# Pairwise bilinear kernel: semaphore counts started from zero, with the first pair of batch tiles peeled out of each engine's loop

A Trainium2 kernel in raw Bass, reviewed for correctness before it was run.

## The reference

~~~python
import numpy as np
import jax
import jax.numpy as jnp
def _softmax(x, axis=-1):
    return jax.nn.softmax(x, axis=axis)
def _gelu(x):
    return jax.nn.gelu(x, approximate=True)
def _silu(x):
    return jax.nn.silu(x)
def _sigmoid(x):
    return jax.nn.sigmoid(x)
def _layernorm(x, axis=-1, eps=1e-05):
    m = jnp.mean(x, axis=axis, keepdims=True)
    v = jnp.var(x, axis=axis, keepdims=True)
    return (x - m) / jnp.sqrt(v + eps)
def _scatter_add(tgt, idx, src, axis=0):
    return tgt.at[idx].add(src)
def _segment_sum(src, seg, n):
    return jax.ops.segment_sum(src, seg, n)
kernel_name = 'mk_rec_standalone_d1_rec_r8_047562'
def setup_inputs(seed: int=0):
    np.random.seed(seed)
    _w = jnp.asarray
    def _rec_inputs():
        import jax
        import jax.numpy as jnp
        _rk = jax.random.key(seed)
        r_x = -0.000521161 + 1.00038 * jax.random.normal(jax.random.fold_in(_rk, 1), (2048, 26, 32), jnp.float32)
        return r_x
    r_x = _rec_inputs()
    def _L0_rec_setup():
        import jax, jax.numpy as jnp
        import numpy as np
        FIELD_SIZE = 26
        EMBED_DIM = 32
        _I, _J = np.triu_indices(FIELD_SIZE, k=1)
        NUM_PAIRS = _I.shape[0]
        key = jax.random.key(seed)
        k1, k2, k3 = jax.random.split(key, 3)
        B = 512
        x = jax.random.normal(k1, (B, FIELD_SIZE, EMBED_DIM), dtype=jnp.float32)
        W = jax.random.normal(k2, (NUM_PAIRS, EMBED_DIM, EMBED_DIM), dtype=jnp.float32) * (1.0 / np.sqrt(EMBED_DIM))
        b = jax.random.normal(k3, (NUM_PAIRS, EMBED_DIM), dtype=jnp.float32) * 0.01
        return {'x': x, 'W': W, 'b': b}
    _L0_rec_all = _L0_rec_setup()
    _L0_rec_in = {k: v for k, v in _L0_rec_all.items() if k in ('W', 'b')}
    del _L0_rec_all
    return {'r_x': r_x, 'L0_rec_W': _L0_rec_in['W'], 'L0_rec_b': _L0_rec_in['b']}
def reference(r_x, L0_rec_W, L0_rec_b):
    import jax
    import jax.numpy as jnp
    def _L0_rec_ref(x, W, b):
        import jax, jax.numpy as jnp
        import numpy as np
        FIELD_SIZE = 26
        EMBED_DIM = 32
        _I, _J = np.triu_indices(FIELD_SIZE, k=1)
        NUM_PAIRS = _I.shape[0]
        i_idx = jnp.asarray(_I)
        j_idx = jnp.asarray(_J)
        v_i = x[:, i_idx, :]
        v_j = x[:, j_idx, :]
        t = jnp.einsum('bpd,ped->bpe', v_i, W) + b[None, :, :]
        return t * v_j
    y = _L0_rec_ref(r_x, L0_rec_W, L0_rec_b)
    return y
_drawn_inputs = setup_inputs
def setup_inputs(seed=0):
    import zlib
    import numpy as np
    out = dict(_drawn_inputs(seed))
    spreads = {}
    factors = {'L0_rec_b': 5.587}
    for name, (base, spread) in spreads.items():
        noise = np.random.default_rng([zlib.crc32(name.encode()), seed]).standard_normal(out[name].shape)
        drawn = base * np.exp(spread * noise) if base else spread * noise
        out[name] = jnp.asarray(drawn.astype(out[name].dtype))
    for name, factor in factors.items():
        out[name] = (out[name] * factor).astype(out[name].dtype)
    return out
~~~

## The kernel before

This version gave wrong values:

~~~text
output 0 (2048, 325, 32): relative error 1.389e+00 (under 2e-2 is asked for); farthest at (1367, 49, 15): -13.123177528381348 for 9.506848335266113
~~~

~~~python
import concourse.bass as bass
from concourse import mybir
from contextlib import ExitStack
def pairwise_bilinear_kernel(nc: bass.Bass, x: bass.AP, W: bass.AP, b: bass.AP, out: bass.AP):
    fp32 = mybir.dt.float32
    bf16 = mybir.dt.bfloat16
    ALU = mybir.AluOpType
    ACT = mybir.ActivationFunctionType
    P = 128
    BATCH, F, D = x.shape
    PAIRS = F * (F - 1) // 2
    TILES = BATCH // P
    COLS = PAIRS * D
    ROWG = P // D
    XG = (F + ROWG - 1) // ROWG
    BANK = 512
    SLOTS = 4
    def npairs(i):
        return F - 1 - i
    x_col = [min(g * P, F * D - P) for g in range(XG)]
    row_group = [(i * D - x_col[i // ROWG]) // D for i in range(F)]
    first_pair = [sum(npairs(k) for k in range(i)) for i in range(F)]
    w_first = [sum(npairs(k) for k in range(i) if row_group[k] == row_group[i]) for i in range(F)]
    W_BLOCKS = max(w_first[i] + npairs(i) for i in range(F))
    VEC, GPS, TRN = "v", "g", "t"
    UNITS = [((i,), GPS if i in (3, 7, 11, 15) else VEC) for i in range(18)]
    UNITS.insert(12, ((), TRN))
    UNITS += [((18, 22), GPS), ((19, 23), VEC), ((20,), VEC), ((21,), VEC), ((24,), VEC)]
    assert len(UNITS) % SLOTS == 0
    NU = len(UNITS)
    vec_upto = [sum(o == VEC for _, o in UNITS[:u + 1]) for u in range(NU)]
    gps_upto = [sum(o == GPS for _, o in UNITS[:u + 1]) for u in range(NU)]
    mm_upto = [sum(o != TRN for _, o in UNITS[:u + 1]) for u in range(NU)]
    NV, NG, NM = vec_upto[-1], gps_upto[-1], mm_upto[-1]
    TU = UNITS.index(((), TRN))
    GC = 2
    CHUNKS = [(0, 4), (4, 8), (8, 14), (14, F - 1)]
    NC = len(CHUNKS)
    chunk_of = {i: c for c, (lo, hi) in enumerate(CHUNKS) for i in range(lo, hi)}
    def last_unit(c):
        return max(u for u, (fields, _) in enumerate(UNITS) if any(chunk_of[i] == c for i in fields))
    x_rows = x.rearrange("(t p) f d -> t p (f d)", p=P)
    out_rows = out.rearrange("(t p) c e -> t p (c e)", p=P)
    BR = 104
    assert COLS % BR == 0
    BC = COLS // BR
    b_flat = b.rearrange("c e -> (c e)")
    parts_dram = nc.dram_tensor("bias_parts", [3, COLS], bf16, kind="Internal").ap()
    ctx = ExitStack()
    with ctx:
        def sb(name, shape, dt):
            return ctx.enter_context(nc.sbuf_tensor(name, shape, dt))
        def sem(name):
            return ctx.enter_context(nc.semaphore(name))
        x_sb = [sb(f"x_sb{h}", [P, F * D], fp32) for h in range(2)]
        xT = [sb(f"xT{h}", [P, XG * P], fp32) for h in range(2)]
        out_sb = [sb(f"out_sb{h}", [P, COLS], fp32) for h in range(2)]
        t_sb = [sb(f"t_sb{n}", [P, 2 * BANK], fp32) for n in range(2)]
        W_sb = sb("W_sb", [P, W_BLOCKS * D], fp32)
        bias_rows = sb("bias_rows", [P, COLS], bf16)
        ones = sb("ones", [P, P], bf16)
        ident = sb("ident", [P, P], fp32)
        b_sb = sb("b_sb", [BR, BC], fp32)
        b_rest = sb("b_rest", [BR, BC], fp32)
        b_parts = sb("b_parts", [BR, 3, BC], bf16)
        slot = [ctx.enter_context(nc.psum_tensor(f"slot{s}", [P, 2 * BANK], fp32)) for s in range(SLOTS)]
        x_in = [sem(f"x_in{h}") for h in range(2)]
        w_in = [sem(f"w_in{g}") for g in range(XG)]
        b_in = sem("b_in")
        b_split = sem("b_split")
        parts_out = sem("parts_out")
        bias_in = sem("bias_in")
        ones_set = sem("ones_set")
        ident_set = sem("ident_set")
        x_turned = sem("x_turned")
        xT_ready = sem("xT_ready")
        mm_done = sem("mm_done")
        vec_done = sem("vec_done")
        act_done = sem("act_done")
        gps_done = sem("gps_done")
        stored = [[sem(f"stored{h}_{c}") for c in range(NC)] for h in range(2)]
        block = ctx.enter_context(nc.Block())
        def over_tiles(eng, tile_steps):
            with eng.Fori(0, TILES // 2 - 1) as k:
                for h in range(2):
                    tile_steps(k * 2 + h, k, h, True)
            for h in range(2):
                tile_steps(TILES - 2 + h, TILES // 2 - 1, h, h == 0)
        @block.sync
        def _(sp):
            sp.dma_start(b_sb[:, :], b_flat.rearrange("(r c) -> r c", r=BR)).then_inc(b_in, 16)
            for h in range(2):
                sp.dma_start(x_sb[h][:, :], x_rows[h, :, :]).then_inc(x_in[h], 16)
            sp.wait_ge(b_split, 4)
            sp.dma_start(parts_dram.rearrange("k (r c) -> r k c", r=BR), b_parts[:, :, :]).then_inc(parts_out, 16)
            sp.wait_ge(parts_out, 16)
            for q in range(ROWG):
                sp.dma_start(bias_rows[D * q:D * q + 3, :], parts_dram[:, :]).then_inc(bias_in, 16)
            def store(k, h):
                t = 2 * k + h
                ends = [last_unit(c) for c in range(NC)]
                steps = [(t * P * COLS + first_pair[lo] * D, (t + 1) * NV + vec_upto[u], t * NG + GC + gps_upto[u])
                         for (lo, _), u in zip(CHUNKS, ends)]
                if not isinstance(k, int):
                    for at, vec, gps in steps:
                        for value in (at * 4, vec, gps):
                            sp.compute_val(value)
                for c, (lo, hi) in enumerate(CHUNKS):
                    a, z = first_pair[lo] * D, first_pair[hi] * D
                    at, vec, gps = steps[c]
                    sp.wait_ge(vec_done, vec)
                    sp.wait_ge(gps_done, gps)
                    sp.dma_start(bass.AP(out.tensor, at, [[COLS, P], [1, z - a]]),
                                 out_sb[h][:, a:z]).then_inc(stored[h][c], 16)
            def next_load(t, h):
                sp.dma_start(x_sb[h][:, :], x_rows[t + 2, :, :]).then_inc(x_in[h], 16)
            with sp.Fori(0, TILES // 2 - 1) as k:
                for h in range(2):
                    store(k, h)
                    next_load(k * 2 + h, h)
            for h in range(2):
                store(TILES // 2 - 1, h)
            for h in range(2):
                for c in range(NC):
                    sp.wait_ge(stored[h][c], 16 * (TILES // 2))
        @block.gpsimd
        def _(pool):
            nc.gpsimd.memset(ident[:, :], 0.0).then_inc(ident_set, 1)
            pool.wait_ge(ident_set, 1)
            nc.gpsimd.affine_select(out=ident[:, :], in_=ident[:, :], compare_op=ALU.not_equal, fill=1.0,
                                    base=0, pattern=[[-1, P]], channel_multiplier=1).then_inc(ident_set, 1)
            pool.sem_inc(gps_done, GC)
            def tile_steps(t, k, h, more):
                pool.wait_ge(x_in[h], k * 16 + 16)
                for c in range(NC):
                    pool.wait_ge(stored[h][c], k * 16)
                for u, (fields, owner) in enumerate(UNITS):
                    if owner != GPS:
                        continue
                    n = gps_upto[u] - 1
                    pool.wait_ge(act_done, t * NG + NG + gps_upto[u])
                    at = 0
                    for i in fields:
                        w = npairs(i) * D
                        a = first_pair[i] * D
                        last = nc.gpsimd.tensor_tensor(out_sb[h][:, a:a + w], t_sb[(h * NG + n) % 2][:, at:at + w],
                                                       x_sb[h][:, (i + 1) * D:F * D], ALU.mult)
                        at += w
                    last.then_inc(gps_done, 1)
            over_tiles(pool, tile_steps)
        @block.scalar
        def _(act):
            for i in range(F - 1):
                q, a, n = row_group[i], w_first[i] * D, npairs(i)
                p0 = first_pair[i]
                act.dma_start(W_sb[D * q:D * q + D, a:a + n * D].rearrange("d (c e) -> d c e", e=D),
                              W[p0:p0 + n, :, :].rearrange("c d e -> d c e")).then_inc(w_in[i // ROWG], 16)
            act.sem_inc(act_done, NG)
            def turn_out(h, tile):
                act.wait_ge(x_turned, tile + 1)
                nc.scalar.activation(xT[h][:, :], slot[TU % SLOTS][:, 0:XG * P], ACT.Copy).then_inc(xT_ready, 1)
            turn_out(0, 0)
            def tile_steps(t, k, h, more):
                for u, (fields, owner) in enumerate(UNITS):
                    if owner == TRN and more:
                        turn_out(1 - h, t + 1)
                    if owner == GPS:
                        n = gps_upto[u] - 1
                        w = sum(npairs(i) for i in fields) * D
                        act.wait_ge(mm_done, t * NM + mm_upto[u])
                        act.wait_ge(gps_done, t * NG + n + 1)
                        nc.scalar.activation(t_sb[(h * NG + n) % 2][:, 0:w], slot[u % SLOTS][:, 0:w],
                                             ACT.Copy).then_inc(act_done, 1)
            over_tiles(act, tile_steps)
        @block.vector
        def _(dve):
            nc.vector.memset(ones[:, :], 1.0).then_inc(ones_set, 1)
            dve.wait_ge(b_in, 16)
            nc.vector.tensor_copy(b_parts[:, 0, :], b_sb[:, :]).then_inc(b_split, 1)
            dve.wait_ge(b_split, 1)
            nc.vector.tensor_tensor(b_rest[:, :], b_sb[:, :], b_parts[:, 0, :], ALU.subtract).then_inc(b_split, 1)
            dve.wait_ge(b_split, 2)
            nc.vector.tensor_copy(b_parts[:, 1, :], b_rest[:, :]).then_inc(b_split, 1)
            dve.wait_ge(b_split, 3)
            nc.vector.tensor_tensor(b_parts[:, 2, :], b_rest[:, :], b_parts[:, 1, :], ALU.subtract).then_inc(b_split, 1)
            dve.sem_inc(vec_done, NV)
            def tile_steps(t, k, h, more):
                dve.wait_ge(x_in[h], k * 16 + 16)
                free = set()
                for u, (fields, owner) in enumerate(UNITS):
                    if owner != VEC:
                        continue
                    dve.wait_ge(mm_done, t * NM + mm_upto[u])
                    at = 0
                    for i in fields:
                        if chunk_of[i] not in free:
                            free.add(chunk_of[i])
                            dve.wait_ge(stored[h][chunk_of[i]], k * 16)
                        w = npairs(i) * D
                        a = first_pair[i] * D
                        last = nc.vector.tensor_tensor(out_sb[h][:, a:a + w], slot[u % SLOTS][:, at:at + w],
                                                       x_sb[h][:, (i + 1) * D:F * D], ALU.mult)
                        at += w
                    last.then_inc(vec_done, 1)
            over_tiles(dve, tile_steps)
        @block.tensor
        def _(pe):
            def turn_x(s, h):
                for g in range(XG):
                    last = nc.tensor.transpose(slot[s][:, g * P:(g + 1) * P], x_sb[h][:, x_col[g]:x_col[g] + P],
                                               ident[:, :])
                last.then_inc(x_turned, 1)
            pe.wait_ge(ident_set, 2)
            pe.wait_ge(x_in[0], 16)
            turn_x(TU % SLOTS, 0)
            pe.wait_ge(ones_set, 1)
            pe.wait_ge(bias_in, 16 * ROWG)
            def tile_steps(t, k, h, more):
                pe.wait_ge(xT_ready, t + 1)
                for u, (fields, owner) in enumerate(UNITS):
                    v = (u - SLOTS) % NU
                    same = int(u >= SLOTS)
                    if UNITS[v][1] == VEC:
                        pe.wait_ge(vec_done, (t + same) * NV + vec_upto[v])
                    elif UNITS[v][1] == GPS:
                        pe.wait_ge(act_done, (t + same) * NG + gps_upto[v])
                    elif more:
                        pe.wait_ge(xT_ready, t + 1 + same)
                    if owner == TRN:
                        if more:
                            pe.wait_ge(x_in[1 - h], k * 16 + 16 + 16 * h)
                            turn_x(u % SLOTS, 1 - h)
                        continue
                    at = 0
                    for i in fields:
                        q = row_group[i]
                        rows = slice(D * q, D * q + D)
                        bias = slice(D * q, D * q + 3)
                        pe.wait_ge(w_in[i // ROWG], 16 * min(ROWG, F - 1 - i // ROWG * ROWG))
                        done = 0
                        w = npairs(i) * D
                        while done < w:
                            m = min(w - done, BANK - at % BANK)
                            ps = slot[u % SLOTS][:, at:at + m]
                            a = first_pair[i] * D + done
                            nc.tensor.matmul(ps, ones[bias, :], bias_rows[bias, a:a + m], start=True, stop=False)
                            a = w_first[i] * D + done
                            g = i // ROWG
                            last = nc.tensor.matmul(ps, xT[h][rows, g * P:(g + 1) * P], W_sb[rows, a:a + m],
                                                    start=False, stop=True)
                            done += m
                            at += m
                    last.then_inc(mm_done, 1)
            over_tiles(pe, tile_steps)
_INS = ['r_x', 'L0_rec_W', 'L0_rec_b']
def kernel(**inputs):
    import numpy as _np
    import concourse.bacc as _bacc
    from concourse import mybir as _mybir
    from concourse.bass_utils import run_bass_kernel_spmd as _run
    nc = _bacc.Bacc("TRN2", target_bir_lowering=False, num_devices=1)
    arrays, args = {}, []
    for name in _INS:
        a = _np.ascontiguousarray(inputs[name])
        arrays[f"in_{name}_dram"] = a
        args.append(nc.dram_tensor(f"in_{name}_dram", a.shape, _mybir.dt.from_np(a.dtype), kind="ExternalInput").ap())
    batch, _, dim = inputs['r_x'].shape
    shape = (batch, inputs['L0_rec_W'].shape[0], dim)
    out = nc.dram_tensor("out_0_dram", shape, _mybir.dt.float32, kind="ExternalOutput").ap()
    pairwise_bilinear_kernel(nc, *args, out)
    r = _run(nc, [arrays], core_ids=[0])
    return r.results[0]["out_0_dram"]
~~~

## The change

The kernel computes, for each of 325 field pairs, the bilinear map of field i plus a bias, times field j. It works on 16 batch tiles spread over PE, ACT, DVE, Pool and SP with hand-placed semaphores. This version drops the initial credits on `vec_done`, `act_done` and `gps_done`, so each semaphore counts only finished work. The first two tiles are peeled ahead of `Fori(1, TILES // 2 - 1)`, and `later()` leaves out waits that have no earlier tile to wait for. The weight waits are kept only for tile 0, since PE needs them once.

~~~diff
--- before.py
+++ after.py
@@ -32,9 +32,8 @@
     gps_upto = [sum(o == GPS for _, o in UNITS[:u + 1]) for u in range(NU)]
     mm_upto = [sum(o != TRN for _, o in UNITS[:u + 1]) for u in range(NU)]
     NV, NG, NM = vec_upto[-1], gps_upto[-1], mm_upto[-1]
     TU = UNITS.index(((), TRN))
-    GC = 2
     CHUNKS = [(0, 4), (4, 8), (8, 14), (14, F - 1)]
     NC = len(CHUNKS)
     chunk_of = {i: c for c, (lo, hi) in enumerate(CHUNKS) for i in range(lo, hi)}
     def last_unit(c):
@@ -79,10 +78,14 @@
         act_done = sem("act_done")
         gps_done = sem("gps_done")
         stored = [[sem(f"stored{h}_{c}") for c in range(NC)] for h in range(2)]
         block = ctx.enter_context(nc.Block())
+        def later(n):
+            return not isinstance(n, int) or n > 0
         def over_tiles(eng, tile_steps):
-            with eng.Fori(0, TILES // 2 - 1) as k:
+            for h in range(2):
+                tile_steps(h, 0, h, True)
+            with eng.Fori(1, TILES // 2 - 1) as k:
                 for h in range(2):
                     tile_steps(k * 2 + h, k, h, True)
             for h in range(2):
                 tile_steps(TILES - 2 + h, TILES // 2 - 1, h, h == 0)
@@ -98,9 +101,9 @@
                 sp.dma_start(bias_rows[D * q:D * q + 3, :], parts_dram[:, :]).then_inc(bias_in, 16)
             def store(k, h):
                 t = 2 * k + h
                 ends = [last_unit(c) for c in range(NC)]
-                steps = [(t * P * COLS + first_pair[lo] * D, (t + 1) * NV + vec_upto[u], t * NG + GC + gps_upto[u])
+                steps = [(t * P * COLS + first_pair[lo] * D, t * NV + vec_upto[u], t * NG + gps_upto[u])
                          for (lo, _), u in zip(CHUNKS, ends)]
                 if not isinstance(k, int):
                     for at, vec, gps in steps:
                         for value in (at * 4, vec, gps):
@@ -113,9 +116,12 @@
                     sp.dma_start(bass.AP(out.tensor, at, [[COLS, P], [1, z - a]]),
                                  out_sb[h][:, a:z]).then_inc(stored[h][c], 16)
             def next_load(t, h):
                 sp.dma_start(x_sb[h][:, :], x_rows[t + 2, :, :]).then_inc(x_in[h], 16)
-            with sp.Fori(0, TILES // 2 - 1) as k:
+            for h in range(2):
+                store(0, h)
+                next_load(h, h)
+            with sp.Fori(1, TILES // 2 - 1) as k:
                 for h in range(2):
                     store(k, h)
                     next_load(k * 2 + h, h)
             for h in range(2):
@@ -128,18 +134,18 @@
             nc.gpsimd.memset(ident[:, :], 0.0).then_inc(ident_set, 1)
             pool.wait_ge(ident_set, 1)
             nc.gpsimd.affine_select(out=ident[:, :], in_=ident[:, :], compare_op=ALU.not_equal, fill=1.0,
                                     base=0, pattern=[[-1, P]], channel_multiplier=1).then_inc(ident_set, 1)
-            pool.sem_inc(gps_done, GC)
             def tile_steps(t, k, h, more):
                 pool.wait_ge(x_in[h], k * 16 + 16)
-                for c in range(NC):
-                    pool.wait_ge(stored[h][c], k * 16)
+                if later(k):
+                    for c in range(NC):
+                        pool.wait_ge(stored[h][c], k * 16)
                 for u, (fields, owner) in enumerate(UNITS):
                     if owner != GPS:
                         continue
                     n = gps_upto[u] - 1
-                    pool.wait_ge(act_done, t * NG + NG + gps_upto[u])
+                    pool.wait_ge(act_done, t * NG + gps_upto[u])
                     at = 0
                     for i in fields:
                         w = npairs(i) * D
                         a = first_pair[i] * D
@@ -154,9 +160,8 @@
                 q, a, n = row_group[i], w_first[i] * D, npairs(i)
                 p0 = first_pair[i]
                 act.dma_start(W_sb[D * q:D * q + D, a:a + n * D].rearrange("d (c e) -> d c e", e=D),
                               W[p0:p0 + n, :, :].rearrange("c d e -> d c e")).then_inc(w_in[i // ROWG], 16)
-            act.sem_inc(act_done, NG)
             def turn_out(h, tile):
                 act.wait_ge(x_turned, tile + 1)
                 nc.scalar.activation(xT[h][:, :], slot[TU % SLOTS][:, 0:XG * P], ACT.Copy).then_inc(xT_ready, 1)
             turn_out(0, 0)
@@ -167,9 +172,10 @@
                     if owner == GPS:
                         n = gps_upto[u] - 1
                         w = sum(npairs(i) for i in fields) * D
                         act.wait_ge(mm_done, t * NM + mm_upto[u])
-                        act.wait_ge(gps_done, t * NG + n + 1)
+                        if later(t) or n >= 2:
+                            act.wait_ge(gps_done, t * NG + n - 1)
                         nc.scalar.activation(t_sb[(h * NG + n) % 2][:, 0:w], slot[u % SLOTS][:, 0:w],
                                              ACT.Copy).then_inc(act_done, 1)
             over_tiles(act, tile_steps)
         @block.vector
@@ -182,9 +188,8 @@
             dve.wait_ge(b_split, 2)
             nc.vector.tensor_copy(b_parts[:, 1, :], b_rest[:, :]).then_inc(b_split, 1)
             dve.wait_ge(b_split, 3)
             nc.vector.tensor_tensor(b_parts[:, 2, :], b_rest[:, :], b_parts[:, 1, :], ALU.subtract).then_inc(b_split, 1)
-            dve.sem_inc(vec_done, NV)
             def tile_steps(t, k, h, more):
                 dve.wait_ge(x_in[h], k * 16 + 16)
                 free = set()
                 for u, (fields, owner) in enumerate(UNITS):
@@ -192,9 +197,9 @@
                         continue
                     dve.wait_ge(mm_done, t * NM + mm_upto[u])
                     at = 0
                     for i in fields:
-                        if chunk_of[i] not in free:
+                        if later(k) and chunk_of[i] not in free:
                             free.add(chunk_of[i])
                             dve.wait_ge(stored[h][chunk_of[i]], k * 16)
                         w = npairs(i) * D
                         a = first_pair[i] * D
@@ -218,15 +223,16 @@
             def tile_steps(t, k, h, more):
                 pe.wait_ge(xT_ready, t + 1)
                 for u, (fields, owner) in enumerate(UNITS):
                     v = (u - SLOTS) % NU
-                    same = int(u >= SLOTS)
-                    if UNITS[v][1] == VEC:
-                        pe.wait_ge(vec_done, (t + same) * NV + vec_upto[v])
-                    elif UNITS[v][1] == GPS:
-                        pe.wait_ge(act_done, (t + same) * NG + gps_upto[v])
-                    elif more:
-                        pe.wait_ge(xT_ready, t + 1 + same)
+                    tv = t if u >= SLOTS else t - 1
+                    if u >= SLOTS or later(t):
+                        if UNITS[v][1] == VEC:
+                            pe.wait_ge(vec_done, tv * NV + vec_upto[v])
+                        elif UNITS[v][1] == GPS:
+                            pe.wait_ge(act_done, tv * NG + gps_upto[v])
+                        elif more:
+                            pe.wait_ge(xT_ready, tv + 2)
                     if owner == TRN:
                         if more:
                             pe.wait_ge(x_in[1 - h], k * 16 + 16 + 16 * h)
                             turn_x(u % SLOTS, 1 - h)
@@ -235,9 +241,10 @@
                     for i in fields:
                         q = row_group[i]
                         rows = slice(D * q, D * q + D)
                         bias = slice(D * q, D * q + 3)
-                        pe.wait_ge(w_in[i // ROWG], 16 * min(ROWG, F - 1 - i // ROWG * ROWG))
+                        if not later(t):
+                            pe.wait_ge(w_in[i // ROWG], 16 * min(ROWG, F - 1 - i // ROWG * ROWG))
                         done = 0
                         w = npairs(i) * D
                         while done < w:
                             m = min(w - done, BANK - at % BANK)
~~~

## The check

The check is the build for the chip, then a run in the instruction-level simulator with its race detector on. The run must end, and the outputs must be finite and agree with the reference within bounds. The ways it can end:

A. it passes
B. a data race: two accesses to the same memory (SBUF, PSUM or DRAM) that nothing orders, a PSUM bank conflict among them
C. a semaphore race: a wait that different increments can meet, or an increment or clear that is not ordered with a wait and can change what the wait sees
D. deadlock or hang: instructions wait on each other for ever, whether the build finds the cycle, the simulator stops, or the run times out
E. NaN or inf turns up in an output or on the way
F. wrong values: finite, but they differ from the reference by more than the check allows
G. a read of memory that was never written or still holds another tile's data, or an access out of bounds
H. the build refuses the kernel: no space, an operand or instruction that the hardware rules do not allow, or a check of the builder such as low-precision accumulation
I. the chip stops the program with an error

## The review, before the run

**Constants.** There are 24 units per tile, with NV = 18, NG = 5 and NM = 23. TRN is unit 12 and uses slot 0. The tiles run 0–1 peeled, 2–13 in the loop (k = 1..6) and 14–15 in the tail, which makes 16 on every engine. SP loads x tiles 0–1 up front, 2–3 in the peel and 4–15 in the loop.

**PSUM slots.** PE reuses a slot after unit `v = (u - SLOTS) % NU`.
- For u ≥ 4 it waits on this tile's count, for example u=4 on `vec_done` ≥ 18t+1 and u=7 on `act_done` ≥ 5t+1.
- For u < 4 and t ≥ 1 it waits on (t-1)·18 + `vec_upto[v]`. At k=1, u=0 this is 33, so it is positive and exact.
- At t=0 the skipped waits concern fresh slots, except slot 0. There `pe.wait_ge(xT_ready, t + 1)` covers ACT's read of the first transposes.
- u=16 waits for `xT_ready` ≥ t+2, the value after this tile's `turn_out`. On the last tile there is no transpose, and u=12 has already waited for unit 8.
- Each slot owns two banks, so no two engines share a bank out of order.

**t_sb.** For global index N = 5t+n, ACT needs N-1 finished Pool operations. `act.wait_ge(gps_done, t * NG + n - 1)` gives exactly that. Only N=0 and N=1 skip it, and both buffers are fresh then. The parity `(h * NG + n) % 2` matches N % 2 because 10k is even.

**out_sb and stores.** DVE and Pool wait for `stored[h][c]` ≥ 16k from k=1 on; k=0 has no earlier store. Store waits for the four chunks are `vec_done` 18t + 3, 6, 11, 18 and `gps_done` 5t + 1, 2, 3, 5. These are the true last units of each chunk. The final wait is 128 for eight stores each.

**x_sb and xT.** The next load follows the last chunk's store, which needs every DVE and Pool operation of the tile. Those follow PE's transposes through `mm_done`. ACT's overwrite of `xT[1-h]` follows `x_turned`, which PE raises after the earlier tile's matmuls.

**Weights and semaphores.** At t=0 PE waits for all seven `w_in` semaphores at full totals (64, and 16 for g=6). Later reads follow in PE's own order. `vec_done`, `act_done`, `gps_done`, `mm_done` and `xT_ready` each have one incrementing engine. DMA semaphores are either waited at full totals or not incremented again until earlier waiters have passed. No wait cycle appears: every wait points to earlier work.

**Build.** The new forms are `t - 1` and `n - 1` on loop values, positive for k ≥ 1. SBUF use is about 140 KB per partition.

**Numerics: the least trusted place.** The reference is `'bpd,ped->bpe'`, so W is indexed [pair, e, d] and the contraction runs over its last axis. The kernel loads `W[p0:p0 + n, :, :].rearrange("c d e -> d c e")`, which puts W's middle axis on the partitions. The Trainium skill's "TensorE: Matmul & The Clock Gate" says a matmul computes lhsT.T @ rhs, so the partition axis is the one summed. `matmul(ps, xT[h][rows, ...], W_sb[rows, a:a + m])` therefore yields Σ_d x[d]·W[p,d,e], the transpose of what is wanted. Both axes are 32, so no shape check objects.

The size agrees with the earlier failure. Only the d = e term is shared, so the squared error is about 2·31/32 = 1.9375. The reference's square is about 1 + 0.0559² = 1.003. The ratio's root is about 1.390, and the earlier run reported 1.389. That leaves little room for any other source of that error.

The diff does not touch this load. The old credit scheme was arithmetically equivalent to the new counts, so rewriting it cannot alter the values. The same error of about 1.39 should return.

**Chances.** A 2%, B 2%, C 2%, D 1%, E 0.5%, F 90%, G 0.5%, H 2%, I 0%.
Forecast: F

## The result

The version gave wrong values.

~~~text
output 0 (2048, 325, 32): relative error 1.389e+00 (under 2e-2 is asked for); farthest at (1367, 49, 15): -13.123177528381348 for 9.506848335266113
~~~

## The repair

A later version passed the same check. Against the failing version:

~~~diff
--- before.py
+++ after.py
@@ -56,6 +56,7 @@
         out_sb = [sb(f"out_sb{h}", [P, COLS], fp32) for h in range(2)]
         t_sb = [sb(f"t_sb{n}", [P, 2 * BANK], fp32) for n in range(2)]
         W_sb = sb("W_sb", [P, W_BLOCKS * D], fp32)
+        W_raw = sb("W_raw", [P, W_BLOCKS * D], fp32)
         bias_rows = sb("bias_rows", [P, COLS], bf16)
         ones = sb("ones", [P, P], bf16)
         ident = sb("ident", [P, P], fp32)
@@ -64,7 +65,8 @@
         b_parts = sb("b_parts", [BR, 3, BC], bf16)
         slot = [ctx.enter_context(nc.psum_tensor(f"slot{s}", [P, 2 * BANK], fp32)) for s in range(SLOTS)]
         x_in = [sem(f"x_in{h}") for h in range(2)]
-        w_in = [sem(f"w_in{g}") for g in range(XG)]
+        w_in = sem("w_in")
+        w_turned = sem("w_turned")
         b_in = sem("b_in")
         b_split = sem("b_split")
         parts_out = sem("parts_out")
@@ -159,8 +161,8 @@
             for i in range(F - 1):
                 q, a, n = row_group[i], w_first[i] * D, npairs(i)
                 p0 = first_pair[i]
-                act.dma_start(W_sb[D * q:D * q + D, a:a + n * D].rearrange("d (c e) -> d c e", e=D),
-                              W[p0:p0 + n, :, :].rearrange("c d e -> d c e")).then_inc(w_in[i // ROWG], 16)
+                act.dma_start(W_raw[D * q:D * q + D, a:a + n * D].rearrange("e (c d) -> e c d", d=D),
+                              W[p0:p0 + n, :, :].rearrange("c e d -> e c d")).then_inc(w_in, 16)
             def turn_out(h, tile):
                 act.wait_ge(x_turned, tile + 1)
                 nc.scalar.activation(xT[h][:, :], slot[TU % SLOTS][:, 0:XG * P], ACT.Copy).then_inc(xT_ready, 1)
@@ -189,6 +191,11 @@
             nc.vector.tensor_copy(b_parts[:, 1, :], b_rest[:, :]).then_inc(b_split, 1)
             dve.wait_ge(b_split, 3)
             nc.vector.tensor_tensor(b_parts[:, 2, :], b_rest[:, :], b_parts[:, 1, :], ALU.subtract).then_inc(b_split, 1)
+            dve.wait_ge(w_in, 16 * (F - 1))
+            for q in range(ROWG):
+                n = max(w_first[i] + npairs(i) for i in range(F - 1) if row_group[i] == q) * D
+                rows = slice(D * q, D * q + D)
+                nc.vector.transpose(W_sb[rows, 0:n], W_raw[rows, 0:n]).then_inc(w_turned, 1)
             def tile_steps(t, k, h, more):
                 dve.wait_ge(x_in[h], k * 16 + 16)
                 free = set()
@@ -219,6 +226,7 @@
             pe.wait_ge(x_in[0], 16)
             turn_x(TU % SLOTS, 0)
             pe.wait_ge(ones_set, 1)
+            pe.wait_ge(w_turned, ROWG)
             pe.wait_ge(bias_in, 16 * ROWG)
             def tile_steps(t, k, h, more):
                 pe.wait_ge(xT_ready, t + 1)
@@ -242,8 +250,6 @@
                         q = row_group[i]
                         rows = slice(D * q, D * q + D)
                         bias = slice(D * q, D * q + 3)
-                        if not later(t):
-                            pe.wait_ge(w_in[i // ROWG], 16 * min(ROWG, F - 1 - i // ROWG * ROWG))
                         done = 0
                         w = npairs(i) * D
                         while done < w:
~~~

## Which parts matter

Each of these was run through the same check:

- only the part of the repair at lines 59 to 59 (from `bias_rows = sb("bias_rows", [P, COLS], bf16)`) of the failing version: gave wrong values, as before
- only the part of the repair at lines 245 to 246 (from `if not later(t):`) of the failing version: failed with a data race ("RaceCondition: Single-core race (core 0) / READ(W_sb) without proper synchronization with prior op WRITE(W_sb) that updates w_in0 to 16, but this READ only waited on w_in0 >= 0. The prior op is SDMA packets on HWDGE queue of Activation (qActDynamicHW) engines 0,1,2,3,4,5,6,7,8,9,10,11,12,13,14,15 (#0 on engine 0). / Prior Instruction I-381 : ACT DMACopy out=[dt.float32@W_sb_set:[[2880, 32], [32, 25], [1, 32]]] in=[dt.float32@in_L0_rec_W_dram_set:[[32, 32], [1024, 25], [1, 32]]] queue=qActDynamicHW mode=Copy oob_is_err=True cce_op=AluOpType.bypass single_")
- the repair without its part at lines 192 to 192 (from `def tile_steps(t, k, h, more):`) of the failing version: deadlocked ("DeadlockException: Deadlock detected! / simulate(): machine quiescent with 25 timeline(s) still parked — deadlock: /   core 0 I-254: parked on SemWait { wait: SyncWait { sync_type: semaphore, id: 114, ant_name: Some("act_done"), wait_mode: sem_ge_imm, wait_value: Some(1), wait_reg: None }, receive_overhead_ns: 35 }")
- the repair without its part at lines 222 to 222 (from `pe.wait_ge(bias_in, 16 * ROWG)`) of the failing version: read memory that it had not written, or went out of bounds ("RuntimeError: Attempt to read data for sbuf tensor W_sb (id: 14) accessed memory that's uninitialized")

## Why

**The fault.** The reference computes `t = jnp.einsum('bpd,ped->bpe', v_i, W)`, so W is indexed [pair, e, d] and the sum runs over its last axis. The kernel loads it with `W[p0:p0 + n, :, :].rearrange("c d e -> d c e")`. The names in that string are only labels. The load puts W's middle axis on the partitions and its last axis along the free dimension.

PE then runs `nc.tensor.matmul(ps, xT[h][rows, g * P:(g + 1) * P], W_sb[rows, a:a + m], ...)`, which sums over partitions. Output column e receives Σ_d x[d]·W[p, d, e], where Σ_d x[d]·W[p, e, d] is wanted. Both axes have size 32, so every shape agrees and nothing is refused.

**The size of the error.** Only the d = e term is common to the two sums. The other 31 differ by two independent weights, each of variance 1/32. The squared difference is about 2·31/32 = 1.9375 times x and v_j factors that cancel. The reference's square is about 1 + 0.0559² = 1.003. The root of the ratio is about 1.390, against 1.389 in the message.

**The change has nothing to do with it.** The message is the same before and after, to the last digit of the farthest element. The semaphore rewrite altered no value that the message shows, and the load lies outside it. Pair 49 is the first pair of field 2; that position has no special meaning for this fault.

**What cures it.** The new load, `W[p0:p0 + n, :, :].rearrange("c e d -> e c d")` into `W_raw`, moves the same bytes to the same layout as before; only the labels are now correct. The cure is the step that follows, `nc.vector.transpose(W_sb[rows, 0:n], W_raw[rows, 0:n])`. The Trainium skill, "VectorE: DVE Perf Modes", says this engine transposes independent 32×32 blocks. Each block here is one pair's [e, d] matrix, so `W_sb` becomes [d, pair, e]. This corrects the values; it does not silence the check.

**What the partial runs show.**
- Declaring `W_raw` alone left the wrong values as they were.
- Dropping only the `w_in` wait in PE's tile loop gave a race on `W_sb`. In the failing version that wait was sound and necessary. In the repair, `pe.wait_ge(w_turned, ROWG)` takes over its duty.
- The repair without that PE wait read `W_sb` uninitialised, because only the DVE transposes write it now.
- The repair without the DVE transposes deadlocked. PE's `w_turned` wait stands ahead of its tile steps, and no instruction is left that increments the semaphore. No matmul then raises `mm_done`, so ACT does not reach its first increment of `act_done`. The printed waiter, `act_done` at 1, fits Pool's first `act_done` wait in tile 0; the message does not name the engine.

**Synchronisation of the repair.** The 25 loads share one `w_in`, which DVE awaits at its full total of 16·25 = 400. The four transposes raise `w_turned` to 4, which PE awaits.

**Not settled.** Loading with `"c e d -> d c e"` straight into `W_sb`, which would need a much higher descriptor count, was not run. Keeping one `w_in` per group beside the transposes was also not run.

## On a chip

Yes: the same load and the same matmul would give the transposed product on a chip, finite and, as far as this fault goes, with no error reported, so at run time only a comparison of the output with a reference would show it; the kernel was not run on a chip. This rests on the kernel's code and on the statement of the Trainium skill, "TensorE: Matmul & The Clock Gate", that a matmul computes lhsT.T @ rhs.

## The review in hindsight

The forecast of F and its cause were right. The deciding step was to set `'bpd,ped->bpe'` against `rearrange("c d e -> d c e")` by axis position and to ignore the letters in the kernel's string: "which puts W's middle axis on the partitions".

The second step was to turn this into a number, "The ratio's root is about 1.390, and the earlier run reported 1.389", which tied the fault to the earlier message. The third was to note that the diff does not touch the load, and that the old credits and the new counts are arithmetically the same. The unchanged message bears this out.

The review also called the weight waits and the slot, `t_sb` and store counts safe; the failing run raised no race or deadlock, and the partial run without the weight wait showed that wait to be needed.

## What to carry to other kernels

When a version with wrong values is changed, check whether the change touches the path that makes them wrong; a rewrite of waits that orders the same work as before gives no reason to expect other values. Compare a weight load with the reference's einsum by axis position, since the names in a rearrange string prove nothing and a square block hides a transpose from every shape check. Work out the relative error that a suspected transpose would give and hold it against the reported figure. When a new stage then becomes the writer of a buffer, make that stage wait for the full total of the loads it reads, and move the reader's wait to that stage's semaphore: here, without the reader's wait the read was of unwritten memory, and without the stage it was a deadlock.
